# A change to a kernel

A Trainium2 kernel in Tile. Each change is traced through the code before it is run; then its result is given, and at the end why.

## The inputs

From the reference program:

~~~python
kernel_name = 'mk_decoder_preln_d2_seqx_r8_9a8519'
~~~

The reference program's inputs, by name, type and shape:

~~~text
x: float32 [16, 256, 128]
ctx_1024: float32 [16, 64, 128]
L0_attn_Wq: float32 [128, 1024]
L0_attn_Wk: float32 [128, 1024]
L0_attn_Wv: float32 [128, 1024]
L0_attn_Wo: float32 [1024, 128]
L0_attn_bo: float32 [128]
L0_xattn_W_lin: float32 [256, 128]
L0_xattn_b_lin: float32 [128]
L0_xattn_W_gate: float32 [256, 128]
L0_xattn_b_gate: float32 [128]
L0_ffn_ln_gamma: float32 [128]
L0_ffn_ln_beta: float32 [128]
L0_ffn_router_w: float32 [128, 8]
L0_ffn_gate_up_w: float32 [8, 128, 1024]
L0_ffn_down_w: float32 [8, 512, 128]
L0_ffn_shared_gate_up_w: float32 [128, 256]
L0_ffn_shared_down_w: float32 [128, 128]
L1_attn_qkv_w: float32 [384, 128]
L1_attn_qkv_b: float32 [384]
L1_attn_out_w: float32 [128, 128]
L1_attn_out_b: float32 [128]
L1_xattn_w_q: float32 [128, 128]
L1_xattn_w_kv: float32 [256, 128]
L1_xattn_w_out: float32 [128, 128]
L1_xattn_b_out: float32 [128]
L1_ffn_gate_w: float32 [128, 8]
L1_ffn_wg: float32 [8, 128, 64]
L1_ffn_wu: float32 [8, 128, 64]
L1_ffn_wd: float32 [8, 64, 128]
L1_ffn_sg: float32 [128, 128]
L1_ffn_su: float32 [128, 128]
L1_ffn_sd: float32 [128, 128]
~~~

## The kernel

This version passes the check below. Parts that the changes do not touch are left out, as marked.

~~~python
import math
from contextlib import ExitStack
import concourse.bass as bass
import concourse.tile as tile
from concourse import mybir
from concourse.masks import make_identity
from concourse._compat import with_exitstack
F32 = mybir.dt.float32
I32 = mybir.dt.int32
AF = mybir.ActivationFunctionType
ALU = mybir.AluOpType
AX = mybir.AxisListType
PSUM = bass.MemoryType.PSUM
P = 128
B, N, D = 16, 256, 128
S = 64
T = B * N
CH = 512
NCHUNK = T // CH
TPC = CH // P
H = 16
E = 8
LN_EPS = 1e-5
BIG = 1e30
def pipelined(units, stages, lags, background=()):
    background = list(background)
    n = len(units)
    for i in range(n + max(lags)):
        for stage, lag in zip(stages, lags):
            if 0 <= i - lag < n:
                stage(units[i - lag])
        if background:
            background.pop(0)()
    for piece in background:
        piece()
@with_exitstack
def kernel_body(ctx: ExitStack, tc: tile.TileContext, a: dict, out: bass.AP):
    nc = tc.nc
    const = ctx.enter_context(tc.tile_pool(name="const", bufs=1))
    resid = ctx.enter_context(tc.tile_pool(name="resid", bufs=1))
    work = ctx.enter_context(tc.tile_pool(name="work", bufs=2))
    small = ctx.enter_context(tc.tile_pool(name="small", bufs=4))
# ... lines 43 to 49 left out
    for c in range(NCHUNK):
        x.append(
            load(
                resid,
                [P, TPC, D],
                x_rows[c * CH : (c + 1) * CH, :].rearrange("(t p) d -> p t d", p=P),
# ... lines 56 to 58 left out
    ident = const.tile([P, P], F32, tag="ident", name="ident")
    make_identity(nc, ident)
    ones = const.tile([P, CH], F32, tag="ones", name="ones")
    nc.vector.memset(ones, 1.0)
    nhalf = const.tile([P, TPC], F32, tag="nhalf", name="nhalf")
    nc.vector.memset(nhalf, -0.5)
    phalf = const.tile([P, TPC], F32, tag="phalf", name="phalf")
    nc.vector.memset(phalf, 0.5)
    def layernorm_stats(src, tag):
        st = small.tile([P, TPC, 6], F32, tag="ln_st", name=f"st_{tag}")
        mv = small.tile([P, TPC, 2], F32, tag="ln_mv", name=f"mv_{tag}")
        for t in range(TPC):
            nc.vector.bn_stats(st[:, t, :], src[:, t, :])
        for t in range(TPC):
            nc.vector.bn_aggr(mv[:, t, :], st[:, t, :])
        ve = small.tile([P, TPC], F32, tag="ln_ve", name=f"ve_{tag}")
        nc.gpsimd.tensor_scalar(ve, mv[:, :, 1], LN_EPS, None, ALU.add)
        rstd = small.tile([P, TPC], F32, tag="ln_rstd", name=f"rstd_{tag}")
        nc.gpsimd.tensor_tensor(rstd, ve, nhalf, ALU.pow)
        return mv, rstd
    def normalise(dst, src, tag):
        mv, rstd = layernorm_stats(src, tag)
        for t in range(TPC):
            nc.vector.tensor_scalar(
                dst[:, t, :], src[:, t, :], mv[:, t, 0:1], rstd[:, t : t + 1],
                ALU.subtract, ALU.mult,
            )
    def transposed(psum_pool, ptag, src, tag):
        ps = psum_pool.tile([P, CH], F32, tag=ptag, name=f"tp_{tag}")
        for t in range(TPC):
            nc.tensor.transpose(ps[:, t * P : (t + 1) * P], src[:, t, :], ident)
        return ps
    def normed_T(dst, psum_pool, ptag, c, tag, xn=None):
        if xn is None:
            xn = work.tile([P, TPC, D], F32, tag="xn", name=f"xn_{tag}")
        normalise(xn, x[c], tag)
        nc.scalar.copy(dst, transposed(psum_pool, ptag, xn, tag))
    with ExitStack() as ph:
        DH = 64
        NPAIR = H // 2
        wpool = ph.enter_context(tc.tile_pool(name="w_a0", bufs=1))
        wq = load(wpool, [P, H * DH], a["L0_attn_Wq"], "wq", nc.scalar)
        wk = load(wpool, [P, H * DH], a["L0_attn_Wk"], "wk", nc.scalar)
        wv = load(wpool, [P, H * DH], a["L0_attn_Wv"], "wv", nc.scalar)
        wo = load(
            wpool, [P, NPAIR, D], a["L0_attn_Wo"].rearrange("(c p) d -> p c d", p=P), "wo",
            nc.scalar,
        )
        bo = load(wpool, [1, D], a["L0_attn_bo"].rearrange("(o d) -> o d", o=1), "bo", nc.scalar)
        strip = wpool.tile([P, H, 2 * P], F32, tag="strip", name="strip0")
        disti = wpool.tile([P, 2 * P], I32, tag="disti", name="disti0")
        nc.gpsimd.iota(disti, [[-1, 2 * P]], base=P, channel_multiplier=1)
        dist = wpool.tile([P, 2 * P], F32, tag="dist", name="dist0")
        nc.vector.tensor_copy(dist, disti)
        base = (2.0**8) ** (1.0 / H)
        for h in range(H):
            nc.vector.tensor_scalar(
                strip[:, h, :], dist, -1.0 / base ** (h + 1), None, ALU.mult
            )
            nc.gpsimd.affine_select(
                strip[:, h, :], strip[:, h, :], [[-1, 2 * P]], ALU.is_ge, BIG,
                base=P, channel_multiplier=1,
            )
# ... lines 122 to 140 stand in the diff
                    qkvp.tile([P, NPAIR, N], F32, tag="k", name=f"k0_{b}"),
                    qkvp.tile([P, 2, H * DH], F32, tag="v", name=f"v0_{b}"),
# ... lines 143 to 247 stand in the diff
                    nc.tensor.matmul(
# ... lines 249 to 291 stand in the diff
    ctx_nat = load(
        wpool, [P, B // 2, D],
        a["ctx_1024"].rearrange("b s d -> (b s) d").rearrange("(c p) d -> p c d", p=P),
        "ctx_nat",
    )
    wcat = wpool.tile([P, 2, 2, D], F32, tag="wcat", name="wcat")
    nc.sync.dma_start(wcat[:, :, 0, :], a["L0_xattn_W_lin"].rearrange("(k p) d -> p k d", p=P))
    nc.sync.dma_start(wcat[:, :, 1, :], a["L0_xattn_W_gate"].rearrange("(k p) d -> p k d", p=P))
    bcat = wpool.tile([1, 2, D], F32, tag="bcat", name="bcat")
    nc.sync.dma_start(bcat[:, 0, :], a["L0_xattn_b_lin"].rearrange("(o d) -> o d", o=1))
    nc.sync.dma_start(bcat[:, 1, :], a["L0_xattn_b_gate"].rearrange("(o d) -> o d", o=1))
    F0 = 512
    NF0 = F0 // P
    gam = load(wpool, [P, 1], a["L0_ffn_ln_gamma"].rearrange("(d o) -> d o", o=1), "gam")
    bet = load(wpool, [P, 1], a["L0_ffn_ln_beta"].rearrange("(d o) -> d o", o=1), "bet")
    rw0 = load(wpool, [P, E], a["L0_ffn_router_w"], "rw0")
    gu0 = load(w0pool, [P, E, 2 * F0], a["L0_ffn_gate_up_w"].rearrange("e d f -> d e f"), "gu0")
    dn0 = load(
        w0pool, [P, E * NF0, D],
        a["L0_ffn_down_w"].rearrange("e f d -> (e f) d").rearrange("(c p) d -> p c d", p=P),
        "dn0",
    )
    sgu0 = load(w0pool, [P, 2 * P], a["L0_ffn_shared_gate_up_w"], "sgu0")
    sdn0 = load(wpool, [P, D], a["L0_ffn_shared_down_w"], "sdn0")
    wqk1 = load(wpool, [P, 2, 4, P], a["L1_attn_wqk"], "wqk1", nc.scalar)
    wv1 = load(wpool, [P, D], a["L1_attn_wv"], "wv1", nc.scalar)
    bqk1 = load(
        wpool, [P, 8], a["L1_attn_bqk"].rearrange("o w g p -> p (o w g)"), "bqk1", nc.scalar
    )
    bv1 = load(wpool, [1, D], a["L1_attn_bv"], "bv1", nc.scalar)
    wo1 = wpool.tile([P, D], F32, tag="wo1", name="wo1")
    for s4 in range(4):
        for g in range(4):
            at, h = (s4 * 4 + g) * 8, 4 * g + (g + s4) % 4
            nc.sync.dma_start(wo1[at : at + 8, :], a["L1_attn_wo"][h * 8 : h * 8 + 8, :])
    bo1 = load(wpool, [1, D], a["L1_attn_out_b"].rearrange("(o d) -> o d", o=1), "bo1", nc.scalar)
# ... lines 328 to 346 left out
    for e in range(E):
        nc.vector.tensor_scalar(
            sel0[:, e, :], ones[0:E, 0:P], ident[0:E, e : e + 1], None, ALU.mult
        )
        nc.vector.tensor_scalar(
            sel1[:, e // 2, e % 2, :], ones[0:E, 0:I1], ident[0:E, e : e + 1], None, ALU.mult
# ... lines 353 to 357 left out
    ctxT = wpool.tile([P, B * S], F32, tag="ctxT", name="ctxT")
    with ExitStack() as ph:
        hold = ph.enter_context(tc.tile_pool(name="hold_x0", bufs=1))
# ... lines 361 to 365 left out
        for half in range(2):
            pc = ps_t.tile([P, 4, P], F32, tag="t", name=f"ctxT_{half}")
            for c in range(4):
                nc.tensor.transpose(pc[:, c, :], ctx_nat[:, half * 4 + c, :], ident)
            nc.vector.tensor_copy(
                ctxT[:, half * 512 : (half + 1) * 512].rearrange("p (c t) -> p c t", c=4), pc
            )
        xn, xnT, wcT = {}, {}, {}
        def prep(c):
            xn[c] = hold.tile([P, TPC, D], F32, tag=f"xn{c}", name=f"xnx0_{c}")
            xnT[c] = hold.tile([P, CH], F32, tag=f"xnT{c}", name=f"xnTx0_{c}")
            wcT[c] = hold.tile([P, CH], F32, tag=f"wcT{c}", name=f"wcT_{c}")
            normed_T(xnT[c], ps_t, "t", c, f"x0_{c}", xn[c])
        def attend(c):
            ps = ps_a.tile([P, N], F32, tag="a", name=f"ax0_{c}")
            for k in range(2):
                b = 2 * c + k
                nc.tensor.matmul(
                    ps[k * S : (k + 1) * S, :], ctxT[:, b * S : (b + 1) * S],
                    xnT[c][:, k * N : (k + 1) * N], start=True, stop=True,
                )
            lr = wk2.tile([P, N], F32, tag="lr", name=f"lr_{c}")
            nc.vector.tensor_scalar(lr, ps, 0.1, None, ALU.mult)
            nc.vector.tensor_tensor(lr, lr, ps, ALU.max)
            sq = wk2.tile([P, N], F32, tag="sq", name=f"sq_{c}")
            ss = small.tile([P, 1], F32, tag="ss", name=f"ss_{c}")
            nc.scalar.activation(sq, lr, AF.Square, accum_out=ss)
            nrm = small.tile([P, 1], F32, tag="nrm", name=f"nrm_{c}")
            nc.gpsimd.tensor_scalar(nrm, ss, 1e-8, None, ALU.add)
            nc.gpsimd.tensor_tensor(nrm, nrm, phalf[:, 0:1], ALU.pow)
            nc.gpsimd.tensor_scalar(nrm, nrm, 1e-8, None, ALU.add)
            r9 = small.tile([P, 1], F32, tag="r9", name=f"r9_{c}")
            nc.vector.reciprocal(r9, nrm)
            nc.vector.tensor_scalar(r9, r9, 9.0, None, ALU.mult)
            ex = wk2.tile([P, N], F32, tag="ex", name=f"ex_{c}")
            nc.scalar.activation(ex, lr, AF.Exp, scale=r9)
            for k in range(2):
                rows = slice(k * S, (k + 1) * S)
                pw = ps_w.tile([P, 2, N], F32, tag="w", name=f"wx0_{c}_{k}")
                nc.tensor.matmul(
                    pw[:, 0, :], ctx_nat[rows, c, :], ex[rows, :], start=True, stop=True
                )
                nc.tensor.matmul(
                    pw[:, 1, :], ones[rows, 0:P], ex[rows, :], start=True, stop=True
                )
                rc = wk2.tile([P, N], F32, tag="rc", name=f"rc_{c}_{k}")
                nc.vector.reciprocal(rc, pw[:, 1, :])
                nc.vector.tensor_tensor(
                    wcT[c][:, k * N : (k + 1) * N], pw[:, 0, :], rc, ALU.mult
                )
        def gate(c):
            ht = wk2.tile([P, TPC, D], F32, tag="ht", name=f"ht_{c}")
            gt = wk2.tile([P, TPC, D], F32, tag="gt", name=f"gt_{c}")
            for th in range(TPC // 2):
                ps = ps_h.tile([P, 2, 2, D], F32, tag="h", name=f"h_{c}_{th}")
                for tt in range(2):
                    t = th * 2 + tt
                    cols = slice(t * P, (t + 1) * P)
                    o = ps[:, tt, :, :]
                    nc.tensor.matmul(o, xnT[c][:, cols], wcat[:, 0, :, :], start=True, stop=False)
                    nc.tensor.matmul(o, wcT[c][:, cols], wcat[:, 1, :, :], start=False, stop=False)
                    nc.tensor.matmul(o, ones[0:1, 0:P], bcat, start=False, stop=True)
                ts2 = slice(th * 2, th * 2 + 2)
# ... lines 429 to 431 left out
            nc.gpsimd.tensor_tensor(df, xn[c], ht, ALU.subtract)
            nc.gpsimd.tensor_tensor(df, df, gt, ALU.mult)
            nc.vector.tensor_tensor(ht, ht, df, ALU.add)
            nc.vector.tensor_tensor(x[c], x[c], ht, ALU.add)
        prep(0)
        for c in range(NCHUNK):
            if c + 1 < NCHUNK:
                prep(c + 1)
            attend(c)
        for c in range(NCHUNK):
            gate(c)
    def route(lg, tag):
        def bc(t):
            return t.unsqueeze(2).to_broadcast([P, TPC, E])
        def new(what, shape=(P, TPC, E)):
            return small.tile(list(shape), F32, tag=f"r_{what}", name=f"{what}_{tag}", bufs=2)
        def first_max(src, k):
# ... lines 449 to 452 left out
            nc.vector.tensor_tensor(eq, eq, rev, ALU.mult)
# ... lines 454 to 459 left out
        nc.vector.scalar_tensor_tensor(rest, oh1, -BIG, lg, ALU.mult, ALU.add)
        m2, oh2 = first_max(rest, 2)
        dm = new("dm", (P, TPC))
        nc.vector.tensor_tensor(dm, m2, m1, ALU.subtract)
        e2 = new("e2", (P, TPC))
        nc.scalar.activation(e2, dm, AF.Exp)
        w1 = new("w1", (P, TPC))
        nc.vector.tensor_scalar(w1, e2, 1.0, None, ALU.add)
        nc.vector.reciprocal(w1, w1)
        w2 = new("w2", (P, TPC))
        nc.vector.tensor_tensor(w2, e2, w1, ALU.mult)
        nc.vector.tensor_tensor(oh1, oh1, bc(w1), ALU.mult)
        nc.vector.tensor_tensor(oh2, oh2, bc(w2), ALU.mult)
        comb = new("comb")
        nc.vector.tensor_tensor(comb, oh1, oh2, ALU.add)
        return comb
    def logits_of(psum_pool, ptag, srcT, rw, tag):
# ... lines 477 to 481 left out
        lg = small.tile([P, TPC, E], F32, tag="r_lg", name=f"lgs_{tag}", bufs=2)
        nc.vector.tensor_copy(lg, pl)
        return lg
    def weights_T(dst, psum_pool, ptag, comb, tag):
        pc = psum_pool.tile([E, CH], F32, tag=ptag, name=f"cT_{tag}")
        for t in range(TPC):
            nc.tensor.matmul(
                pc[:, t * P : (t + 1) * P], comb[:, t, :], ident, start=True, stop=True
            )
        nc.vector.tensor_copy(dst, pc)
    with ExitStack() as ph:
        xtp = ph.enter_context(tc.tile_pool(name="xt_f0", bufs=2))
# ... lines 494 to 496 left out
        ps_m = ph.enter_context(tc.tile_pool(name="ps_mf0", bufs=2, space=PSUM))
        ps_y = ph.enter_context(tc.tile_pool(name="ps_yf0", bufs=2, space=PSUM))
        xT, cT, mid = {}, {}, {}
        def prep1(c):
            xn = work.tile([P, TPC, D], F32, tag="xn", name=f"xnf0_{c}")
            normalise(xn, x[c], f"f0a_{c}")
            xn2 = work.tile([P, TPC, D], F32, tag="xn2", name=f"xn2f0_{c}")
            normalise(xn2, xn, f"f0b_{c}")
            mid[c] = xn2
        def prep2(c):
            xT[c] = xtp.tile([P, CH], F32, tag="xT", name=f"xTf0_{c}")
            ps = transposed(ps_m, "m", mid.pop(c), f"f0_{c}")
            nc.vector.tensor_scalar(xT[c], ps, gam, bet, ALU.mult, ALU.add)
        def prep3(c):
            mid[c] = route(logits_of(ps_m, "m", xT[c], rw0, f"f0_{c}"), f"f0_{c}")
        def prep4(c):
            cT[c] = xtp.tile([E, CH], F32, tag="cT", name=f"cTf0_{c}")
            weights_T(cT[c], ps_m, "m", mid.pop(c), f"f0_{c}")
        def experts(c):
            py = ps_y.tile([P, CH], F32, tag="y", name=f"yf0_{c}")
            pending = []
            state = {}
            def down(last):
                w, hh, first = pending.pop(0)
                nc.tensor.matmul(py, w, hh, start=first, stop=last)
            def piece(n, e, f):
                if e == E:
                    wg, wu, wd, xe = sgu0[:, 0:P], sgu0[:, P:], sdn0, xT[c]
                else:
                    if f == 0:
                        pc = ps_m.tile([P, CH], F32, tag="m", name=f"cb0_{c}_{e}")
                        nc.tensor.matmul(pc, sel0[:, e, :], cT[c], start=True, stop=True)
                        state["xe"] = wk3.tile([P, CH], F32, tag="xe", name=f"xe_{c}_{e}")
                        nc.vector.tensor_tensor(state["xe"], xT[c], pc, ALU.mult)
                    xe = state["xe"]
                    wg = gu0[:, e, f * P : (f + 1) * P]
                    wu = gu0[:, e, F0 + f * P : F0 + (f + 1) * P]
                    wd = dn0[:, e * NF0 + f, :]
                pg = ps_g.tile([P, CH], F32, tag="g", name=f"g0_{c}_{n}")
                pu = ps_u.tile([P, CH], F32, tag="u", name=f"u0_{c}_{n}")
                nc.tensor.matmul(pg, wg, xT[c], start=True, stop=True)
                nc.tensor.matmul(pu, wu, xe, start=True, stop=True)
                if len(pending) > 1:
                    down(False)
                gs = wk3.tile([P, CH], F32, tag="gs", name=f"gs0_{c}_{n}")
                nc.vector.tensor_scalar(gs, pg, -10.0, 10.0, ALU.max, ALU.min)
                nc.scalar.activation(gs, gs, AF.Silu)
                hh = wk3.tile([P, CH], F32, tag="hh", name=f"hh0_{c}_{n}", bufs=4)
                nc.vector.tensor_tensor(hh, gs, pu, ALU.mult)
                pending.append((wd, hh, n == 0))
            def finish():
# ... lines 548 to 550 left out
                nc.scalar.copy(ys, py.rearrange("p (t q) -> p t q", t=TPC))
                ps = transposed(ps_m, "m", ys, f"y0_{c}")
                nc.vector.tensor_tensor(
                    x[c], x[c], ps.rearrange("p (t d) -> p t d", t=TPC), ALU.add
                )
            order = [(E, 0)] + [(e, f) for e in range(E) for f in range(NF0)]
            return [lambda n=n, e=e, f=f: piece(n, e, f) for n, (e, f) in enumerate(order)], finish
        for step in (prep1, prep2, prep3, prep4):
            step(0)
        for c in range(NCHUNK):
            pieces, finish = experts(c)
            for n, piece in enumerate(pieces):
                piece()
                if c + 1 < NCHUNK:
                    for at, step in ((8, prep1), (14, prep2), (18, prep3), (26, prep4)):
                        if n == at:
# ... lines 567 to 569 left out
    def project_out(b, po, w, bias, sb_pool, psum_pool, tag):
        oT = sb_pool.tile([P, N], F32, tag="oT", name=f"oT_{tag}_{b}")
        nc.scalar.copy(oT, po)
        ps = psum_pool.tile([P, 2, D], F32, tag="m", name=f"y_{tag}_{b}")
        for it in range(2):
            nc.tensor.matmul(
                ps[:, it, :], oT[:, it * P : (it + 1) * P], w, start=True, stop=False
            )
            nc.tensor.matmul(ps[:, it, :], ones[0:1, 0:P], bias, start=False, stop=True)
        xs = x[b // 2][:, (b % 2) * 2 : (b % 2) * 2 + 2, :]
        nc.vector.tensor_tensor(xs, xs, ps, ALU.add)
    with ExitStack() as ph:
        DH1 = D // H
        NQ = H // 4
        cp = ph.enter_context(tc.tile_pool(name="c_a1", bufs=1))
        xtp = ph.enter_context(tc.tile_pool(name="xt_a1", bufs=2))
        qkvp = ph.enter_context(tc.tile_pool(name="qkv_a1", bufs=2))
        pp = ph.enter_context(tc.tile_pool(name="p_a1", bufs=10))
        ps_s = ph.enter_context(tc.tile_pool(name="ps_s1", bufs=4, space=PSUM))
        ps_m = ph.enter_context(tc.tile_pool(name="ps_m1", bufs=3, space=PSUM))
        ps_o = ph.enter_context(tc.tile_pool(name="ps_o1", bufs=1, space=PSUM))
        strip = cp.tile([P, H, 3 * P], F32, tag="strip", name="strip1")
# ... lines 592 to 596 left out
        nc.vector.tensor_scalar(ndist, dist, -1.0, None, ALU.mult)
        nc.vector.tensor_tensor(dist, dist, ndist, ALU.max)
        for h in range(H):
            nc.vector.tensor_scalar(strip[:, h, :], dist, 0.5**h, None, ALU.mult)
        vpad = []
        for i in range(2):
            vp = cp.tile([P, 2, H, 32], F32, tag=f"vpad{i}", name=f"vpad{i}")
            nc.gpsimd.memset(vp, 0.0)
            nc.gpsimd.memset(vp[:, :, :, DH1], 1.0)
            vpad.append(vp)
# ... lines 607 to 610 left out
        nc.vector.tensor_scalar(bqs, bqk1[:, 0:4], qscale, None, ALU.mult)
        xnT, qk, oa, on, probs, probsT = {}, {}, {}, {}, {}, {}
        def prep(c):
            xnT[c] = xtp.tile([P, CH], F32, tag="xnT", name=f"xnT1_{c}")
            normed_T(xnT[c], ps_m, "m", c, f"a1_{c}")
            nc.gpsimd.tensor_tensor(
                x[c], x[c], bob.unsqueeze(1).to_broadcast([P, TPC, D]), ALU.add
            )
        def qk_piece(b, which, g0):
            if b not in qk:
                qk[b] = (
                    qkvp.tile([P, 4, N], F32, tag="q", name=f"q1_{b}"),
                    qkvp.tile([P, 4, N], F32, tag="k", name=f"k1_{b}"),
                )
            lo = (b % 2) * N
            ps = ps_m.tile([P, 2, N], F32, tag="m", name=f"pqk1_{b}_{which}_{g0}")
            for u in range(2):
                nc.tensor.matmul(
                    ps[:, u, :], wqk1[:, which, g0 + u, :], xnT[b // 2][:, lo : lo + N],
                    start=True, stop=True,
                )
            for u in range(2):
                dst = qk[b][which][:, g0 + u, :]
                if which == 0:
                    nc.scalar.activation(
                        dst, ps[:, u, :], AF.Identity, bias=bqs[:, g0 + u : g0 + u + 1],
                        scale=qscale,
                    )
                else:
                    nc.vector.tensor_scalar(
                        dst, ps[:, u, :], bqk1[:, 4 + g0 + u : 5 + g0 + u], None, ALU.add
                    )
        def v_piece(b):
            lo = (b % 2) * N
            ps = ps_m.tile([P, 2, H, DH1], F32, tag="m", name=f"pv1_{b}")
            for jt in range(2):
                nc.tensor.matmul(
                    ps[:, jt, :, :].rearrange("p h d -> p (h d)"),
                    xnT[b // 2][:, lo + jt * P : lo + (jt + 1) * P], wv1, start=True, stop=True,
                )
            bv = bvb.rearrange("p (h d) -> p h d", h=H).unsqueeze(1)
            nc.vector.tensor_tensor(
                vpad[b % 2][:, :, :, 0:DH1], ps, bv.to_broadcast([P, 2, H, DH1]), ALU.add
            )
        def heads_of(s4):
            return [(4 * g + (g + s4) % 4, g, (g + s4) % 4) for g in range(4)]
        def scores(u):
# ... lines 658 to 661 left out
            for two in (quad[0:2], quad[2:4]):
                for it in range(2):
                    for h, g, r in two:
                        rows = slice(r * 32, (r + 1) * 32)
# ... lines 666 to 669 left out
            for h, _, _ in quad:
                pr = pp.tile([P, 2, N], F32, tag="pr", name=f"p1_{b}_{h}")
                nm = small.tile([P, 2], F32, tag="nm1", name=f"nm1_{b}_{h}", bufs=10)
                for it in range(2):
                    nc.vector.tensor_tensor_reduce(
                        out=pr[:, it, :], in0=ps[h][:, it, :],
                        in1=strip[:, h, (1 - it) * P : (1 - it) * P + N],
                        scale=1.0, scalar=3e38, op0=ALU.add, op1=ALU.min,
                        accum_out=nm[:, it : it + 1],
# ... lines 679 to 684 left out
        def flip(u):
            b, s4 = u
            for h, g, _ in heads_of(s4):
                pr = probs.pop((b, h))
                ps = ps_m.tile([P, 2, N], F32, tag="m", name=f"t1_{b}_{h}")
                for it in range(2):
                    for jt in range(2):
                        nc.tensor.transpose(
                            ps[:, jt, it * P : (it + 1) * P], pr[:, it, jt * P : (jt + 1) * P],
                            ident,
                        )
                pT = pp.tile([P, 2, N], F32, tag="pT", name=f"pT1_{b}_{h}")
                if g % 2:
                    nc.scalar.copy(pT, ps)
                else:
                    nc.vector.tensor_copy(pT, ps)
                probsT[b, h] = pT
        def values(u):
            b, s4 = u
            if s4 == 0:
                oa[b] = qkvp.tile([P, NQ, N], F32, tag="oa", name=f"oa1_{b}")
            po = ps_o.tile([P, N], F32, tag="o", name=f"o1_{b}_{s4}")
            for jt in range(2):
                for h, g, _ in heads_of(s4):
                    nc.tensor.matmul(
                        po[g * 32 : (g + 1) * 32, :], vpad[b % 2][:, jt, h, :],
                        probsT[b, h][:, jt, :], start=(jt == 0), stop=(jt == 1),
                    )
            for h, _, _ in heads_of(s4):
                del probsT[b, h]
            nc.scalar.copy(oa[b][:, s4, :], po)
        def normalise_out(b, it):
            if it == 0:
                on[b] = qkvp.tile([P, 2, H, DH1], F32, tag="on", name=f"on1_{b}")
# ... lines 719 to 725 left out
            rs = small.tile([P, H], F32, tag="rs1", name=f"rs1_{b}_{it}")
# ... lines 727 to 731 left out
        def project(b):
# ... lines 733 to 738 left out
            oT = qkvp.tile([P, 2, P], F32, tag="oT", name=f"oT1_{b}")
            nc.scalar.copy(oT, ps)
            return oT
        def add_out(b, oT):
# ... lines 743 to 745 left out
            xs = x[b // 2][:, (b % 2) * 2 : (b % 2) * 2 + 2, :]
            nc.vector.tensor_tensor(xs, xs, ps, ALU.add)
        with tc.manual_schedule(engines={mybir.EngineType.PE}):
# ... lines 749 to 757 left out
            units = [(b, s4) for b in range(B) for s4 in range(NQ)]
            held = {}
            for i in range(len(units) + 5):
                b, s4 = divmod(i, NQ)
                nxt = b + 1
                first, second = [], []
# ... lines 764 to 792 left out
    with ExitStack() as ph:
        cp = ph.enter_context(tc.tile_pool(name="c_x1", bufs=1))
        xtp = ph.enter_context(tc.tile_pool(name="xt_x1", bufs=2))
        kbp = ph.enter_context(tc.tile_pool(name="kb_x1", bufs=2))
        pp = ph.enter_context(tc.tile_pool(name="p_x1", bufs=3))
        ptp = ph.enter_context(tc.tile_pool(name="pt_x1", bufs=2))
        ps_s = ph.enter_context(tc.tile_pool(name="ps_sx1", bufs=2, space=PSUM))
        ps_t = ph.enter_context(tc.tile_pool(name="ps_tx1", bufs=1, space=PSUM))
        ps_o = ph.enter_context(tc.tile_pool(name="ps_ox1", bufs=1, space=PSUM))
        ps_m = ph.enter_context(tc.tile_pool(name="ps_mx1", bufs=1, space=PSUM))
        wq_u = cp.tile([P, D], F32, tag="wq_u", name="wq_u")
        wk_u = cp.tile([P, D], F32, tag="wk_u", name="wk_u")
        for dst, src in ((wq_u, wqx), (wk_u, wkx)):
# ... lines 806 to 822 left out
        for half in range(2):
            cols = slice(half * 512, (half + 1) * 512)
# ... lines 825 to 829 left out
        for b4 in range(0, B, 4):
# ... lines 831 to 840 left out
            for u in range(2):
                for m in range(4):
                    c0 = 2 * DH1 * m + DH1 * u
                    rows = slice(u * S, (u + 1) * S)
# ... lines 845 to 847 left out
        qx, kb, live = {}, {}, {}
        def prep(c):
            xnT = xtp.tile([P, CH], F32, tag="xnT", name=f"xnTx1_{c}")
            normed_T(xnT, ps_m, "m", c, f"x1_{c}")
            nc.gpsimd.tensor_tensor(
                x[c], x[c], boxb.unsqueeze(1).to_broadcast([P, TPC, D]), ALU.add
            )
            ps = ps_m.tile([P, CH], F32, tag="m", name=f"pqx_{c}")
            nc.tensor.matmul(ps, wq_u, xnT, start=True, stop=True)
            qx[c] = xtp.tile([P, CH], F32, tag="qx", name=f"qx_{c}")
            nc.scalar.activation(qx[c], ps, AF.Copy, scale=DH1**-0.5)
# ... lines 859 to 866 left out
        def scores(u):
            b, it = u
            lo = (b % 2) * N + it * P
            ps = ps_s.tile([P, H, S], F32, tag="s", name=f"sx_{b}_{it}")
            for half in range(2):
                hs = slice(half * 8, half * 8 + 8)
                nc.tensor.matmul(
                    ps[:, hs, :], qx[b // 2][:, lo : lo + P], kb[b][:, hs, :],
                    start=True, stop=True,
                )
            nm = small.tile([P, H], F32, tag="nmx", name=f"nmx_{b}_{it}")
            nc.vector.tensor_reduce(nm, ps, AX.X, ALU.max, negate=True)
            pr = pp.tile([P, H, S], F32, tag="pr", name=f"px_{b}_{it}")
            nc.vector.tensor_tensor(pr, ps, nm.unsqueeze(2).to_broadcast([P, H, S]), ALU.add)
            nc.scalar.activation(pr, pr, AF.Exp)
            sm = small.tile([P, H], F32, tag="smx", name=f"smx_{b}_{it}")
            nc.vector.tensor_reduce(sm, pr, AX.X, ALU.add)
            nc.vector.reciprocal(sm, sm)
            nc.gpsimd.tensor_tensor(pr, pr, sm.unsqueeze(2).to_broadcast([P, H, S]), ALU.mult)
            live[u] = pr
        def flip(u):
            b, it = u
            pr = live.pop(u)
            ps = ps_t.tile([P, 8, P], F32, tag="t", name=f"tx_{b}_{it}")
            for m in range(8):
                nc.tensor.transpose(
                    ps[:, m, :], pr[:, 2 * m : 2 * m + 2, :].rearrange("p h j -> p (h j)"), ident
                )
            if it == 0:
                live[b, "pT"] = ptp.tile([P, 8, 2, P], F32, tag="pT", name=f"pTx_{b}")
            nc.scalar.copy(live[b, "pT"][:, :, it, :], ps)
        def values(u):
            b, it = u
            if it == 0:
                return
            pT = live.pop((b, "pT"))
            po = ps_o.tile([P, N], F32, tag="o", name=f"ox_{b}")
            for m in range(4):
                for half in range(2):
                    nc.tensor.matmul(
                        po[half * S : (half + 1) * S, :], vbd[:, b, half, m, :],
                        pT[:, half * 4 + m, :, :].rearrange("p t i -> p (t i)"),
                        start=(m == 0), stop=(m == 3),
                    )
            oT = pp.tile([P, N], F32, tag="oT", name=f"oTx_{b}", bufs=2)
            nc.scalar.copy(oT, po)
            ps = ps_m.tile([P, 2, D], F32, tag="m", name=f"yx_{b}")
            for it in range(2):
                nc.tensor.matmul(
                    ps[:, it, :], oT[:, it * P : (it + 1) * P], wox, start=True, stop=True
                )
            xs = x[b // 2][:, (b % 2) * 2 : (b % 2) * 2 + 2, :]
            nc.vector.tensor_tensor(xs, xs, ps, ALU.add)
# ... lines 920 to 935 left out
        xtp = ph.enter_context(tc.tile_pool(name="xt_f1", bufs=2))
# ... lines 937 to 939 left out
        ps_m = ph.enter_context(tc.tile_pool(name="ps_mf1", bufs=2, space=PSUM))
# ... lines 941 to 1016 left out
    bias = np.asarray(inputs["L1_attn_qkv_b"]).reshape(16, 3, 8)
    w = [w[:, i].reshape(128, 128).T for i in range(3)]
    bias = [bias[:, i].reshape(1, 128) for i in range(3)]
# ... lines 1020 to 1045 left out
~~~

## The check

Each version is built for the chip and then run in the instruction-level simulator with its race detector on. The run must end, and the outputs must be finite and agree with the reference within bounds. A version can fail by a data race, a semaphore race, a deadlock, NaN or inf, wrong values, a read of memory that it has not written, or a refusal by the build. The simulator fills memory that was never written with NaN and refuses most reads of bytes that still belong to an earlier tile. Tile gives a tile its slot at its first write; tiles of one tag take their slots in the order in which the code first writes them, while other ready work may be reordered; a deadlock over slots is found when the kernel is built.

## Change 1, to the kernel above

~~~diff
--- before.py
+++ after.py
@@ -122,19 +122,41 @@
         bob = wpool.tile([P, D], F32, tag="bob", name="bob")
         xtp = ph.enter_context(tc.tile_pool(name="xt_a0", bufs=2))
         qkvp = ph.enter_context(tc.tile_pool(name="qkv_a0", bufs=2))
-        pp = ph.enter_context(tc.tile_pool(name="p_a0", bufs=10))
+        pp = ph.enter_context(tc.tile_pool(name="p_a0", bufs=8))
         ps_s = ph.enter_context(tc.tile_pool(name="ps_s0", bufs=4, space=PSUM))
         ps_m = ph.enter_context(tc.tile_pool(name="ps_m0", bufs=3, space=PSUM))
         ps_o = ph.enter_context(tc.tile_pool(name="ps_o0", bufs=1, space=PSUM))
-        NQ = H // 4
-        xnT, qkv, oT, probs, probsT = {}, {}, {}, {}, {}
-        def prep(c):
-            xnT[c] = xtp.tile([P, CH], F32, tag="xnT", name=f"xnT0_{c}")
-            normed_T(xnT[c], ps_m, "m", c, f"a0_{c}")
+        xnT, qkv, oT, lnv = {}, {}, {}, {}
+        ps_of, pr_of, nm_of, sm_of, tp_of, pT_of, o_of, m_of = ({} for _ in range(8))
+        def stats(c, t0):
+            if t0 == 0:
+                lnv[c] = small.tile([P, TPC, 2], F32, tag="ln_mv0", name=f"mv_a0_{c}", bufs=2)
+            for t in (t0, t0 + 1):
+                st = small.tile([P, 6], F32, tag="ln_st0", name=f"st_a0_{c}_{t}")
+                nc.vector.bn_stats(st, x[c][:, t, :])
+                nc.vector.bn_aggr(lnv[c][:, t, :], st)
+        def normed(c):
+            mv = lnv.pop(c)
+            ve = small.tile([P, TPC], F32, tag="ln_ve0", name=f"ve_a0_{c}", bufs=2)
+            nc.gpsimd.tensor_scalar(ve, mv[:, :, 1], LN_EPS, None, ALU.add)
+            rstd = small.tile([P, TPC], F32, tag="ln_rstd0", name=f"rstd_a0_{c}", bufs=2)
+            nc.gpsimd.tensor_tensor(rstd, ve, nhalf, ALU.pow)
+            xn = work.tile([P, TPC, D], F32, tag="xn", name=f"xn_a0_{c}")
+            for t in range(TPC):
+                nc.gpsimd.tensor_scalar(
+                    xn[:, t, :], x[c][:, t, :], mv[:, t, 0:1], rstd[:, t : t + 1],
+                    ALU.subtract, ALU.mult,
+                )
             nc.gpsimd.tensor_tensor(
                 x[c], x[c], bob.unsqueeze(1).to_broadcast([P, TPC, D]), ALU.add
             )
-        def qk_piece(b, pair, which):
+            lnv[c] = xn
+        def turn(c):
+            m_of["x", c] = transposed(ps_m, "m", lnv.pop(c), f"a0_{c}")
+        def turned(c):
+            xnT[c] = xtp.tile([P, CH], F32, tag="xnT", name=f"xnT0_{c}")
+            nc.scalar.copy(xnT[c], m_of.pop(("x", c)))
+        def qk_mm(b, pair, which):
             if b not in qkv:
                 qkv[b] = (
                     qkvp.tile([P, NPAIR, N], F32, tag="q", name=f"q0_{b}"),
@@ -143,105 +165,30 @@
                 )
             lo = (b % 2) * N
             w = (wq, wk)[which]
-            ps = ps_m.tile([P, 2, N], F32, tag="m", name=f"pqk0_{b}_{pair}")
+            ps = ps_m.tile([P, 2, N], F32, tag="m", name=f"pqk0_{b}_{pair}_{which}")
             for u in range(2):
                 nc.tensor.matmul(
                     ps[:, u, :], w[:, (pair + u) * P : (pair + u + 1) * P],
                     xnT[b // 2][:, lo : lo + N], start=True, stop=True,
                 )
+            m_of["qk", b, pair, which] = ps
+        def qk_out(b, pair, which):
             dst = qkv[b][which][:, pair : pair + 2, :]
-            if which == 0:
-                nc.scalar.activation(dst, ps, AF.Copy, scale=-(DH**-0.5))
-            elif pair % 4 == 0:
-                nc.scalar.copy(dst, ps)
-            else:
-                nc.vector.tensor_copy(dst, ps)
-        def v_piece(b, jt, half):
+            scale = (-(DH**-0.5), 1.0)[which]
+            nc.scalar.activation(dst, m_of.pop(("qk", b, pair, which)), AF.Copy, scale=scale)
+        def v_mm(b, jt, half):
             lo = (b % 2) * N
             ps = ps_m.tile([P, 512], F32, tag="m", name=f"pv0_{b}_{jt}_{half}")
-            cols = slice(half * 512, half * 512 + 512)
             nc.tensor.matmul(
-                ps, xnT[b // 2][:, lo + jt * P : lo + (jt + 1) * P], wv[:, cols],
-                start=True, stop=True,
-            )
-            if jt == 0:
-                nc.scalar.copy(qkv[b][2][:, jt, cols], ps)
-            else:
-                nc.vector.tensor_copy(qkv[b][2][:, jt, cols], ps)
-        def scores(u):
-            b, qd = u
-            q, k, _ = qkv[b]
-            heads = range(4 * qd, 4 * qd + 4)
-            ps = {h: ps_s.tile([P, 3 * P], F32, tag="s", name=f"s0_{b}_{h}") for h in heads}
-            for pair in (2 * qd, 2 * qd + 1):
-                for cols, iq, nk in (
-                    (slice(0, P), slice(0, P), P), (slice(P, 3 * P), slice(P, N), N)
-                ):
-                    for h in (2 * pair, 2 * pair + 1):
-                        rows = slice((h % 2) * DH, (h % 2 + 1) * DH)
-                        nc.tensor.matmul(
-                            ps[h][:, cols], q[rows, pair, iq], k[rows, pair, 0:nk],
-                            start=True, stop=True,
-                        )
-            for h in heads:
-                softmax(b, h, ps[h])
-        def softmax(b, h, ps):
-            pr = pp.tile([P, 3 * P], F32, tag="pr", name=f"p0_{b}_{h}")
-            nm = small.tile([P, 2], F32, tag="nm0", name=f"nm0_{b}_{h}", bufs=10)
-            sm = small.tile([P, 2], F32, tag="sm0", name=f"sm0_{b}_{h}", bufs=10)
-            rs = small.tile([P, 2], F32, tag="rs0", name=f"rs0_{b}_{h}", bufs=10)
-            parts = (
-                (0, slice(0, P), strip[:, h, P : 2 * P]),
-                (1, slice(P, 3 * P), strip[:, h, :]),
-            )
-            for it, cols, bias in parts:
-                nc.vector.tensor_tensor_reduce(
-                    out=pr[:, cols], in0=ps[:, cols], in1=bias, scale=1.0, scalar=3e38,
-                    op0=ALU.add, op1=ALU.min, accum_out=nm[:, it : it + 1],
-                )
-            for it, cols, _ in parts:
-                nc.scalar.activation(
-                    pr[:, cols], pr[:, cols], AF.Exp, bias=nm[:, it : it + 1], scale=-1.0,
-                    accum_out=sm[:, it : it + 1],
-                )
-            nc.vector.reciprocal(rs, sm)
-            for it, cols, _ in parts:
-                nc.gpsimd.tensor_scalar(
-                    pr[:, cols], pr[:, cols], rs[:, it : it + 1], 1.0, ALU.mult, ALU.mult
-                )
-            probs[b, h] = pr
-        def flip(u):
-            b, qd = u
-            for h in range(4 * qd, 4 * qd + 4):
-                pr = probs.pop((b, h))
-                ps = ps_m.tile([P, 3 * P], F32, tag="m", name=f"t0_{b}_{h}")
-                for blk in range(3):
-                    cols = slice(blk * P, (blk + 1) * P)
-                    nc.tensor.transpose(ps[:, cols], pr[:, cols], ident)
-                pT = pp.tile([P, 3 * P], F32, tag="pT", name=f"pT0_{b}_{h}")
-                nc.vector.tensor_copy(pT, ps)
-                probsT[b, h] = pT
-        def values(u):
-            b, qd = u
-            v = qkv[b][2]
-            if qd == 0:
-                oT[b] = qkvp.tile([P, NPAIR, N], F32, tag="oT", name=f"oT0_{b}")
-            po = ps_o.tile([P, 2, N], F32, tag="o", name=f"o0_{b}_{qd}")
-            for i in range(2):
-                pair = 2 * qd + i
-                for jt, c0 in ((0, 0), (1, P)):
-                    for h in (2 * pair, 2 * pair + 1):
-                        rows = slice((h % 2) * DH, (h % 2 + 1) * DH)
-                        pT = probsT[b, h]
-                        nc.tensor.matmul(
-                            po[rows, i, c0:N], v[:, jt, h * DH : (h + 1) * DH],
-                            pT[:, 0:N] if jt == 0 else pT[:, N:],
-                            start=(jt == 0), stop=(jt == 1),
-                        )
-            for h in range(4 * qd, 4 * qd + 4):
-                del probsT[b, h]
-            nc.scalar.copy(oT[b][:, 2 * qd : 2 * qd + 2, :], po)
-        def project_out(b):
+                ps, xnT[b // 2][:, lo + jt * P : lo + (jt + 1) * P],
+                wv[:, half * 512 : half * 512 + 512], start=True, stop=True,
+            )
+            m_of["v", b, jt, half] = ps
+        def v_out(b, jt, half):
+            nc.vector.tensor_copy(
+                qkv[b][2][:, jt, half * 512 : half * 512 + 512], m_of.pop(("v", b, jt, half))
+            )
+        def y_mm(b):
             ps = ps_m.tile([P, 2, D], F32, tag="m", name=f"y0_{b}")
             for it in range(2):
                 for pair in range(NPAIR):
@@ -249,43 +196,165 @@
                         ps[:, it, :], oT[b][:, pair, it * P : (it + 1) * P], wo[:, pair, :],
                         start=(pair == 0), stop=(pair == NPAIR - 1),
                     )
+            m_of["y", b] = ps
+        def y_out(b):
             xs = x[b // 2][:, (b % 2) * 2 : (b % 2) * 2 + 2, :]
-            nc.vector.tensor_tensor(xs, xs, ps, ALU.add)
-        with tc.manual_schedule(engines={mybir.EngineType.PE}):
+            nc.vector.tensor_tensor(xs, xs, m_of.pop(("y", b)), ALU.add)
+        def scores(u):
+            b, pair = u
+            q, k, _ = qkv[b]
+            heads = (2 * pair, 2 * pair + 1)
+            for h in heads:
+                ps_of[b, h] = ps_s.tile([P, 3 * P], F32, tag="s", name=f"s0_{b}_{h}")
+            for cols, iq, nk in (
+                (slice(0, P), slice(0, P), P), (slice(P, 3 * P), slice(P, N), N)
+            ):
+                for h in heads:
+                    rows = slice((h % 2) * DH, (h % 2 + 1) * DH)
+                    nc.tensor.matmul(
+                        ps_of[b, h][:, cols], q[rows, pair, iq], k[rows, pair, 0:nk],
+                        start=True, stop=True,
+                    )
+        PARTS = ((0, slice(0, P)), (1, slice(P, 3 * P)))
+        def greatest(u, i):
+            b, h = u[0], 2 * u[1] + i
+            ps = ps_of.pop((b, h))
+            pr = pr_of[b, h] = pp.tile([P, 3 * P], F32, tag="pr", name=f"p0_{b}_{h}")
+            nm = nm_of[b, h] = small.tile([P, 2], F32, tag="nm0", name=f"nm0_{b}_{h}", bufs=8)
+            for it, cols in PARTS:
+                nc.vector.tensor_tensor_reduce(
+                    out=pr[:, cols], in0=ps[:, cols],
+                    in1=strip[:, h, P : 2 * P] if it == 0 else strip[:, h, :],
+                    scale=1.0, scalar=3e38, op0=ALU.add, op1=ALU.min,
+                    accum_out=nm[:, it : it + 1],
+                )
+        def exponentials(u, i):
+            b, h = u[0], 2 * u[1] + i
+            pr, nm = pr_of[b, h], nm_of.pop((b, h))
+            sm = sm_of[b, h] = small.tile([P, 2], F32, tag="sm0", name=f"sm0_{b}_{h}", bufs=8)
+            for it, cols in PARTS:
+                nc.scalar.activation(
+                    pr[:, cols], pr[:, cols], AF.Exp, bias=nm[:, it : it + 1], scale=-1.0,
+                    accum_out=sm[:, it : it + 1],
+                )
+        def scaled(u, i):
+            b, h = u[0], 2 * u[1] + i
+            pr = pr_of[b, h]
+            rs = small.tile([P, 2], F32, tag="rs0", name=f"rs0_{b}_{h}", bufs=8)
+            nc.vector.reciprocal(rs, sm_of.pop((b, h)))
+            for it, cols in PARTS:
+                nc.gpsimd.tensor_scalar(
+                    pr[:, cols], pr[:, cols], rs[:, it : it + 1], 1.0, ALU.mult, ALU.mult
+                )
+        def flip(u, i):
+            b, h = u[0], 2 * u[1] + i
+            pr = pr_of.pop((b, h))
+            ps = tp_of[b, h] = ps_m.tile([P, 3 * P], F32, tag="m", name=f"t0_{b}_{h}")
+            for blk in range(3):
+                cols = slice(blk * P, (blk + 1) * P)
+                nc.tensor.transpose(ps[:, cols], pr[:, cols], ident)
+        def flipped(u, i):
+            b, h = u[0], 2 * u[1] + i
+            pT_of[b, h] = pp.tile([P, 3 * P], F32, tag="pT", name=f"pT0_{b}_{h}")
+            nc.vector.tensor_copy(pT_of[b, h], tp_of.pop((b, h)))
+        def values(u):
+            b, pair = u
+            v = qkv[b][2]
+            po = o_of[u] = ps_o.tile([P, N], F32, tag="o", name=f"o0_{b}_{pair}")
+            for jt, c0 in ((0, 0), (1, P)):
+                for h in (2 * pair, 2 * pair + 1):
+                    rows = slice((h % 2) * DH, (h % 2 + 1) * DH)
+                    pT = pT_of[b, h]
+                    nc.tensor.matmul(
+                        po[rows, c0:N], v[:, jt, h * DH : (h + 1) * DH],
+                        pT[:, 0:N] if jt == 0 else pT[:, N:],
+                        start=(jt == 0), stop=(jt == 1),
+                    )
+            for h in (2 * pair, 2 * pair + 1):
+                del pT_of[b, h]
+        def values_out(u):
+            b, pair = u
+            if pair == 0:
+                oT[b] = qkvp.tile([P, NPAIR, N], F32, tag="oT", name=f"oT0_{b}")
+            nc.scalar.copy(oT[b][:, pair, :], o_of.pop(u))
+        ordered = {
+            mybir.EngineType.PE, mybir.EngineType.DVE, mybir.EngineType.Activation
+        }
+        with tc.manual_schedule(engines=ordered):
             pb = ps_m.tile([P, D], F32, tag="m", name="pbob")
             nc.tensor.matmul(pb, ones[0:1, 0:P], bo, start=True, stop=True)
             nc.scalar.copy(bob, pb)
-            prep(0)
+            for t0 in (0, 2):
+                stats(0, t0)
+            normed(0)
+            turn(0)
+            turned(0)
             for pair in range(0, NPAIR, 2):
                 for which in range(2):
-                    qk_piece(0, pair, which)
+                    qk_mm(0, pair, which)
+                    qk_out(0, pair, which)
             for half in range(2):
                 for jt in range(2):
-                    v_piece(0, jt, half)
-            units = [(b, qd) for b in range(B) for qd in range(NQ)]
-            for i in range(len(units) + 2):
-                b, qd = divmod(i, NQ)
+                    v_mm(0, jt, half)
+                    v_out(0, jt, half)
+            units = [(b, p) for b in range(B) for p in range(NPAIR)]
+            n = len(units)
+            for i in range(n + 6):
+                b, p = divmod(i, NPAIR)
                 nxt = b + 1
-                first, second = [], []
+                def at(lag):
+                    return units[i - lag] if 0 <= i - lag < n else None
+                pieces = []
                 if nxt < B:
-                    first.append(lambda: qk_piece(nxt, 2 * qd, 0))
-                    second.append(lambda: qk_piece(nxt, 2 * qd, 1))
-                    second.append(lambda: v_piece(nxt, qd % 2, qd // 2))
-                if qd == 2 and b >= 1:
-                    second.append(lambda: project_out(b - 1))
-                if qd == 2 and nxt + 1 < B and (nxt + 1) % 2 == 0:
-                    first.insert(0, lambda: prep((nxt + 1) // 2))
-                if i < len(units):
-                    scores(units[i])
-                for piece in first:
-                    piece()
-                if 0 <= i - 1 < len(units):
-                    flip(units[i - 1])
-                for piece in second:
-                    piece()
-                if 0 <= i - 2 < len(units):
-                    values(units[i - 2])
-            project_out(B - 1)
+                    key = (nxt, p // 2 * 2, p % 2)
+                    pieces.append((lambda: qk_mm(*key), None, lambda: qk_out(*key)))
+                    if p % 2 == 0:
+                        vkey = (nxt, p // 2 % 2, p // 4)
+                        pieces.append((lambda: v_mm(*vkey), lambda: v_out(*vkey), None))
+                if p == 5 and 1 <= b:
+                    pieces.append((lambda: y_mm(b - 1), lambda: y_out(b - 1), None))
+                if p == 7 and b % 2 == 0 and b // 2 + 1 < NCHUNK:
+                    c = b // 2 + 1
+                    pieces.append((lambda: turn(c), None, lambda: turned(c)))
+                for mm, _, _ in pieces:
+                    mm()
+                if at(3):
+                    flip(at(3), 0)
+                    flip(at(3), 1)
+                if at(0):
+                    scores(at(0))
+                if at(4):
+                    values(at(4))
+                if at(1):
+                    greatest(at(1), 0)
+                if at(2):
+                    scaled(at(2), 0)
+                for _, out_v, _ in pieces:
+                    if out_v:
+                        out_v()
+                if at(2):
+                    scaled(at(2), 1)
+                if at(1):
+                    greatest(at(1), 1)
+                if at(3):
+                    flipped(at(3), 0)
+                    flipped(at(3), 1)
+                if b % 2 == 0 and b // 2 + 1 < NCHUNK:
+                    if p in (1, 3):
+                        stats(b // 2 + 1, p - 1)
+                    elif p == 4:
+                        normed(b // 2 + 1)
+                if at(1):
+                    exponentials(at(1), 0)
+                for _, _, out_a in pieces:
+                    if out_a:
+                        out_a()
+                if at(1):
+                    exponentials(at(1), 1)
+                if at(4):
+                    values_out(at(4))
+            y_mm(B - 1)
+            y_out(B - 1)
     wpool = ctx.enter_context(tc.tile_pool(name="w_rest", bufs=1))
     moe0 = ExitStack()
     w0pool = moe0.enter_context(tc.tile_pool(name="w_f0", bufs=1, side="right"))
~~~

### Trace

1. The diff, in order.
 - `pp` goes from 10 to 8 buffers. `ps_s` (4), `ps_m` (3), `ps_o` (1) and `qkvp` (2) are unchanged.
 - `prep` splits into `stats`, `normed`, `turn` and `turned`, with tags `ln_mv0`, `ln_st0`, `ln_ve0`, `ln_rstd0`, `xn`, `m` and `xnT`. Normalising moves to GpSimd.
 - `qk_piece` and `v_piece` split into `qk_mm`/`qk_out` and `v_mm`/`v_out`. `qk_out` is always on ScalarE, `v_out` always on VectorE.
 - `project_out` splits into `y_mm`/`y_out`.
 - The four-head unit becomes a two-head unit: `scores`, `greatest`, `exponentials`, `scaled`, `flip`, `flipped`, `values`, `values_out`. `nm0`, `sm0` and `rs0` get 8 buffers, and `po` becomes `[P, N]`.
 - `manual_schedule` now lists PE, DVE and Activation.
 - The loop runs `n + 6` trips with 8 pairs per batch. The lags are 0 scores, 1 greatest/exponentials, 2 scaled, 3 flip/flipped, 4 values.

2. `stats` and `normed`. With b even, `stats(c, 0)` runs at p=1, `stats(c, 2)` at p=3, `normed(c)` at p=4 and `turn(c)` at p=7, with c = b//2+1. For c=1 (b=0) all four `mv` columns exist before `ve` reads them. All GpSimd operands of `normed` (`x`, `mv`, `ve`, `nhalf`, `rstd`, `xn`, `bob`) are SBUF, as the Trainium skill's PSUM page requires. Does adding `bob` to `x[c]` spoil the normalisation? That add comes after the four reads of `x[c]` in `normed`, and Tile tracks the write-after-read. `y_out` for batches 2 and 3, which also changes `x[1]`, comes from trip 29 on. Closed.

3. `xnT`. `turned(1)` sits at i=7. Its first use is `qk_mm(2, 0, 0)` at i=8. For c=2, `turned` is at i=23 and takes the slot of `xnT[0]`, last read by the pieces of batch 1 at i≤7. Closed.

4. Indices of the pieces. `key = (nxt, p // 2 * 2, p % 2)` gives pairs 0, 2, 4, 6, each with q then k. `vkey` at p=0, 2, 4, 6 gives (jt, half) = (0,0), (1,0), (0,1), (1,1). All of q, k and v is covered. The lambdas are called in the trip that made them, so late binding does no harm.

5. Does `ps_m` with 3 buffers jam when an even trip takes four tiles (qk, v, flip 0, flip 1)? Flip 1 can take the slot of the same trip's qk tile. `qk_out` follows `exponentials(at(1), 0)` on ScalarE. That needs `greatest(at(1), 0)`, first in the trip's VectorE list, which reads scores of the trip before. None of these needs a later PE instruction. The other tiles need slots read out in the previous trip. Taken alone, this ring turns.

6. `ps_s`, `ps_o` and `pp`. `scores(at(0))` takes two of four slots; those of `at(2)` were read by `greatest` the trip before. `po` of `at(4)` waits for `values_out` of `at(5)`, one trip earlier. `pr` lives from lag 1 to the flip at lag 3, so 6 of 8 are in use. `pT` lives from lag 3 to lag 4, 4 of 8. `nm0` lasts within lag 1 and `sm0` from lag 1 to 2. The cut to 8 is harmless.

7. `oT` and `y_mm`. The last `values_out` of batch b-1 is at i = 8(b-1)+7+4 = 8b+3, and `y_mm(b-1)` is at 8b+5. Batch 15 ends at i=131, and the loop runs to i=133 before `y_mm(B - 1)`. Closed. In `values`, head rows 0–63 and 64–127 are separate quadrants, so the `start` of one does not clear the other's bits.

8. Do q, k and v in `qkvp`, two buffers each, free in time? q and k of batch 0 are last read by `scores` at i=7. Batch 2 first writes q at i=8 and k at i=9. Those two close.

9. v is held longer. `qkvp.tile([P, 2, H * DH], F32, tag="v", name=f"v0_{b}")` carries no buffer count of its own, so two slots hold. `v0_0` is first written in the prologue and `v0_1` at i=0. `v0_2` is first written by `v_out(2, 0, 0)` at b=1, p=0, i=8, and needs the slot of `v0_0`. The readers of `v0_0` are `values((0, pair))` at lag 4, i = 4 to 11. The last is `values((0, 7))` at i=11.

10. Can PE reach `values((0, 7))` while `v_out(2, 0, 0)` waits? It reads `pT_of[0, 14]` and `pT_of[0, 15]`. These are written by `flipped((0, 7), 0)` and `flipped((0, 7), 1)`, VectorE copies at lag 3, i=10. `v_out(2, 0, 0)` is also a VectorE copy, at i=8, issued in the block `for _, out_v, _ in pieces`, two trips ahead of those copies. Even `flipped((0, 5), ·)` of trip 8 itself is listed after it.

11. Might another order open this? VectorE is in `ordered`, and the block keeps the written order of its engines. The cycle is then: `v_out(2, 0, 0)` waits for the release of `v0_0`; the release waits for `values((0, 5))`, `values((0, 6))` and `values((0, 7))`; these wait for `flipped` copies; those copies stand behind `v_out(2, 0, 0)` on VectorE. No other engine can write `pT`.

12. Did the earlier version have a line that kept this open? Its `manual_schedule(engines={mybir.EngineType.PE})` ordered PE alone, so the `pT` copies could pass a stalled v copy, and jt=0 was copied by ScalarE. The change removes both freedoms and stretches the values lag so that three full trips of VectorE work lie between.

13. Weighing. Stages, indices, operands and PSUM rings close. The v slot does not: from batch 2's first v write, VectorE waits on PE, and PE waits on later VectorE work, on every schedule that keeps the listed order. It precedes any numerical outcome, because slots are resolved during the build. The forecast is a deadlock over the two `v` slots, found at build at about trip 8.

Verdict before the run: it deadlocks (chance of passing: 4 in 100).

### Result

The version deadlocked.

~~~text
DeadlockException: Deadlock detected!
Tile v0_2_635 (needed by I-668, InstTensorCopy from kernel.py::188) is waiting for a slot of tag 'v' of pool 'qkv_a0' (bufs=2); all of that tag's slots are held by v0_0_232, v0_1_279.
Tile pqk0_2_0_1_689 (needed by I-690, InstMatmult from kernel.py::170) is waiting for a slot of tag 'm' of pool 'ps_m0' (bufs=3); all of that tag's slots are held by pv0_2_0_0_639, t0_0_10_641, t0_0_11_645.
If the tiles on a line above must be live at the same time, raise bufs= for their tag or give some of them another tag.
  line 1111, in kernel: with tile.TileContext(nc) as tc:
~~~

## Trying a fix

Steps 9 and 10 found it: v0_2 is written by v_out while v0_0 and v0_1 hold tag v; t0_0_10 and t0_0_11 wait behind it. A third slot closes it. Separately, trip 133 (b=16, p=5) already adds batch 15, then the tail repeats it; end at n + 5.

~~~diff
--- before.py
+++ after.py
@@ -162,5 +162,5 @@
                     qkvp.tile([P, NPAIR, N], F32, tag="q", name=f"q0_{b}"),
                     qkvp.tile([P, NPAIR, N], F32, tag="k", name=f"k0_{b}"),
-                    qkvp.tile([P, 2, H * DH], F32, tag="v", name=f"v0_{b}"),
+                    qkvp.tile([P, 2, H * DH], F32, tag="v", name=f"v0_{b}", bufs=3),
                 )
             lo = (b % 2) * N
@@ -300,5 +300,5 @@
             units = [(b, p) for b in range(B) for p in range(NPAIR)]
             n = len(units)
-            for i in range(n + 6):
+            for i in range(n + 5):
                 b, p = divmod(i, NPAIR)
                 nxt = b + 1
~~~

With three slots, v0_3 first needs v0_0 at trip 16, after its last read at trip 11. The slot adds 8 KiB per partition, against 6 KiB that the cut of pr and pT to 8 buffers frees, so space should hold. The shorter loop ends at trip 132, past values_out at 131, and leaves batch 15 to the tail alone. The remaining risk is a fault in left-out lines or another ring. Chance of passing: 88 in 100.

The patched version passed the check.

The run confirms both hunks together; neither was tested alone, and the patched version was not run on a chip. The patch cures the deadlock by adding storage, without more ordering, and ends the loop before a second addition of batch 15. It gives up 8 KiB per partition; no overlap or stage of the change is lost. That the double addition alone would fail was not shown.

## Why change 1 failed

The deciding rule is in the message: a tile gets no slot while all of its tag's slots are held. The code supplies the engine order that closes the cycle, with DVE now in `ordered`.

In the kernel before the change, the last `pT` copies that batch 0's values need, those of `flip((0, 3))` at i=4, are written before `v_piece(2, 0, 0)` in the same trip, and that v copy is on ScalarE. Only PE was ordered.

The second fault has its own rule: an update in place must run once per batch. `n + 6` trips reach i=133, whose condition `p == 5 and 1 <= b` already holds for the batch that the tail projects.

On a chip. The build stops while the instructions are being ordered, so no program exists and nothing reaches a chip.

The trace in hindsight. The forecast of a deadlock over the `v` slots was right, and steps 9 to 11 decided it.

Step 7 wrongly ends "Closed": it names i=133 without noticing that b=16, p=5 already issues `y_mm(15)` and `y_out(15)`. The trailing calls would add batch 15 a second time. The deadlock hid this; no run showed it.

Step 12, "stretches the values lag so that three full trips of VectorE work lie between", is false. The lag was two four-head units and is four two-head units, eight heads both times. The last needed `flipped` is at i=10, two trips after i=8. Step 12 also credits the earlier version to `pT` copies passing a stalled v copy, but none that `v0_0` needed had to. What grew is the flip lag, from one four-head unit to three two-head units, four heads to six.

To carry over. Where an engine's order is fixed, check for each tile tag that the last readers of the slot being reused do not depend on work listed after the new tile's first write on that engine. Also evaluate the drain trips' conditions before accepting a tail call after the loop.
